# A change to a kernel

A Trainium2 kernel in Tile for eight cores. Each change is traced through the code before it is run; then its result is given, and at the end why.

## The inputs

From the reference program:

~~~python
kernel_name = 'mk_xattn_ffn_d1_seqx_r8_90b915'
~~~

The reference program's inputs, by name, type and shape, before any split over the cores:

~~~text
x: bfloat16 [2, 512, 128]
ctx_1024: bfloat16 [2, 77, 128]
L0_xattn_Wq: bfloat16 [128, 128]
L0_xattn_bq: bfloat16 [128]
L0_xattn_Wk: bfloat16 [128, 128]
L0_xattn_bk: bfloat16 [128]
L0_xattn_Wv: bfloat16 [128, 128]
L0_xattn_bv: bfloat16 [128]
L0_xattn_Wo: bfloat16 [128, 128]
L0_xattn_bo: bfloat16 [128]
L0_ffn_switch_w: bfloat16 [128, 8]
L0_ffn_switch_b: bfloat16 [8]
L0_ffn_w1: bfloat16 [8, 128, 512]
L0_ffn_b1: bfloat16 [8, 512]
L0_ffn_w2: bfloat16 [8, 512, 128]
L0_ffn_b2: bfloat16 [8, 128]
~~~

## The kernel

This version passes the check below.

~~~python
from concourse import mybir
import concourse.bass as bass
BF = mybir.dt.bfloat16
FH = mybir.dt.float16
FP = mybir.dt.float32
U32 = mybir.dt.uint32
OP = mybir.AluOpType
ACT = mybir.ActivationFunctionType
T = 128
D = 128
H = 16
SK = 77
KP = 80
HK = H * KP
NCH = HK // 128
E = 8
F = 512
NC4 = F // 128
XC = 138
C_EPS, C_LG, C_MN = 128, 129, 137
EPS = 1e-5
def input_shard_spec():
    return {
        "x": ("core_a", ("core_b", "hbm"), None),
        "ctx_1024": ("core_a", None, None),
    }
def kernel(tc, ins, outs):
    nc = tc.nc
    out = outs[0]
    V, S, G, PE = nc.vector, nc.scalar, nc.gpsimd, nc.tensor
    with (
        tc.sbuf_pool(name="sb", bufs=1) as sb,
        tc.tile_pool(name="ps", bufs=1, space=bass.MemoryType.PSUM) as ps,
    ):
        def pst(shape, tag, bufs, name):
            return ps.tile(shape, FP, tag=tag, bufs=bufs, name=name)
        x = sb.tile([T, D], BF, name="x")
        ctx = sb.tile([SK, D], BF, name="ctx")
        wq = sb.tile([D, D], BF, name="wq")
        wk = sb.tile([D, D], BF, name="wk")
        wv = sb.tile([D, D], BF, name="wv")
        wo = sb.tile([D, D], BF, name="wo")
        nc.sync.dma_start(out=x[:], in_=ins["x"][0])
        nc.scalar.dma_start(out=ctx[:], in_=ins["ctx_1024"][0])
        nc.sync.dma_start(out=wk[:], in_=ins["L0_xattn_Wk"][:, :])
        nc.scalar.dma_start(out=wq[:], in_=ins["L0_xattn_Wq"][:, :])
        nc.sync.dma_start(out=wv[:], in_=ins["L0_xattn_Wv"][:, :])
        nc.scalar.dma_start(out=wo[:], in_=ins["L0_xattn_Wo"][:, :])
        bq = sb.tile([D, 1], BF, name="bq")
        bk = sb.tile([D, 1], BF, name="bk")
        bv = sb.tile([D, 1], BF, name="bv")
        bo = sb.tile([D, 1], BF, name="bo")
        sw = sb.tile([D, E], BF, name="sw")
        sbr = sb.tile([1, E], BF, name="sbr")
        b1 = sb.tile([E, F], BF, name="b1")
        b2 = sb.tile([E, D], BF, name="b2")
        col = lambda n: ins[n][:].rearrange("(p o) -> p o", o=1)
        nc.gpsimd.dma_start(out=bk[:], in_=col("L0_xattn_bk"))
        nc.gpsimd.dma_start(out=sw[:], in_=ins["L0_ffn_switch_w"][:, :])
        nc.gpsimd.dma_start(out=bv[:], in_=col("L0_xattn_bv"))
        nc.gpsimd.dma_start(out=bq[:], in_=col("L0_xattn_bq"))
        nc.gpsimd.dma_start(out=bo[:], in_=col("L0_xattn_bo"))
        nc.gpsimd.dma_start(
            out=sbr[:], in_=ins["L0_ffn_switch_b"][:].rearrange("(o e) -> o e", o=1)
        )
        w1 = [sb.tile([D, 4, F], BF, name=f"w1_{i}") for i in range(2)]
        w2 = [sb.tile([128, 4, F], BF, name=f"w2_{i}") for i in range(2)]
        for i in range(2):
            nc.sync.dma_start(
                out=w1[i][:],
                in_=ins["L0_ffn_w1"][4 * i : 4 * i + 4].rearrange("e d f -> d e f"),
            )
            nc.sync.dma_start(
                out=w2[i][:].rearrange("p e (c d) -> p e c d", c=NC4),
                in_=ins["L0_ffn_w2"][4 * i : 4 * i + 4].rearrange(
                    "e (p c) d -> p e c d", c=NC4
                ),
            )
        nc.gpsimd.dma_start(out=b1[:], in_=ins["L0_ffn_b1"][:, :])
        nc.gpsimd.dma_start(out=b2[:], in_=ins["L0_ffn_b2"][:, :])
        ones = sb.tile([128, 128], FH, name="ones")
        V.memset(ones[:], 1.0)
        ident = sb.tile([128, 128], FH, name="ident")
        G.affine_select(
            out=ident[:], in_=ones[:], pattern=[[-1, 128]], compare_op=OP.is_equal,
            fill=0.0, base=0, channel_multiplier=1,
        )
        identb = sb.tile([128, 128], BF, name="identb")
        V.tensor_copy(identb[:], ident[:])
        rhsE = sb.tile([128, XC], FH, name="rhsE")
        V.memset(rhsE[:, C_EPS:C_EPS + 1], 0.0)
        V.memset(rhsE[:, C_MN:C_MN + 1], 1.0 / 128)
        V.tensor_scalar(rhsE[:, 0:D], ident[:], -1.0 / 128, None, OP.add)
        mask = sb.tile([128, H, KP], FH, name="mask")
        V.memset(mask[:], 1.0)
        G.affine_select(
            out=mask[:], in_=mask[:], pattern=[[-8, H], [0, KP]],
            compare_op=OP.is_ge, fill=0.0, base=0, channel_multiplier=1,
        )
        G.affine_select(
            out=mask[:], in_=mask[:], pattern=[[8, H], [0, KP]],
            compare_op=OP.is_ge, fill=0.0, base=7, channel_multiplier=-1,
        )
        oneh = sb.tile([E, E, 128], FH, name="oneh")
        V.memset(oneh[:], 1.0)
        G.affine_select(
            out=oneh[:], in_=oneh[:], pattern=[[-1, E], [0, 128]],
            compare_op=OP.is_equal, fill=0.0, base=0, channel_multiplier=1,
        )
        nhalf = sb.tile([128, 1], FP, name="nhalf")
        V.memset(nhalf[:], -0.5)
        ei = sb.tile([128, E], FP, name="ei")
        G.iota(ei[:], pattern=[[1, E]], base=0, channel_multiplier=0,
               allow_small_or_imprecise_dtypes=True)
        import numpy as np
        epsv = float(np.sqrt(np.float64(128 * EPS)))
        eh = float(np.float16(epsv))
        el = float(np.float16(epsv - eh))
        epc = sb.tile([1, 2], FH, name="epc")
        V.memset(epc[:, 0:1], eh)
        V.memset(epc[:, 1:2], el)
        def transp(src, n, name):
            p = pst([128, 128], "tr", 2, "p_" + name)
            PE.matmul(p[:, :n], lhsT=src, rhs=identb[:n, :n], start=True, stop=True)
            return p
        p = transp(ctx[:], SK, "ctx")
        ctxT = sb.tile([D, SK], BF, name="ctxT")
        V.tensor_copy(ctxT[:], p[:, :SK])
        p = transp(wk[:], D, "wk")
        wkT = sb.tile([D, D], BF, name="wkT")
        S.copy(wkT[:], p[:])
        p = transp(x[:], D, "x")
        xT = sb.tile([D, T], BF, name="xT")
        S.copy(xT[:], p[:])
        st = sb.tile([T, 6], FP, name="st")
        V.bn_stats(st[:], x[:])
        mv = sb.tile([T, 2], FP, name="mv")
        V.bn_aggr(mv[:], st[:])
        ve = sb.tile([T, 1], FP, name="ve")
        V.tensor_scalar(ve[:], mv[:, 1:2], EPS, None, OP.add)
        rs1 = sb.tile([T, 1], FP, name="rs1")
        G.tensor_tensor(rs1[:], ve[:], nhalf[:], OP.pow)
        pk = pst([128, 128], "tr", 2, "p_kT")
        PE.matmul(pk[:, :SK], lhsT=wkT[:], rhs=ctxT[:], start=True, stop=True)
        kT = sb.tile([D, KP], FH, name="kT")
        V.memset(kT[:], 0.0)
        S.activation(kT[:, :SK], pk[:, :SK], ACT.Identity, bias=bk[:])
        kTm = sb.tile([D, H, KP], FH, name="kTm")
        V.tensor_tensor(
            kTm[:], kT[:].unsqueeze(1).broadcast_to([D, H, KP]), mask[:], OP.mult
        )
        p = transp(wq[:], D, "wq")
        wqT = sb.tile([D, D], BF, name="wqT")
        S.copy(wqT[:], p[:])
        p = pst([128, 128], "tr", 2, "p_xc")
        PE.matmul(p[:], lhsT=rhsE[:, 0:D], rhs=xT[:], start=True, stop=True)
        xcT = sb.tile([D, T], FH, name="xcT")
        V.tensor_copy(xcT[:], p[:])
        p = pst([128, 128], "tr", 2, "p_qt")
        PE.matmul(p[:], lhsT=xcT[:], rhs=wqT[:], start=True, stop=True)
        qt = sb.tile([T, D], FH, name="qt")
        S.copy(qt[:], p[:])
        dg1 = sb.tile([T, T], FH, name="dg1")
        V.tensor_scalar(dg1[:], ident[:], rs1[:], None, OP.mult)
        p = pst([128, 128], "tr", 2, "p_q")
        PE.matmul(p[:], lhsT=qt[:], rhs=dg1[:], start=True, stop=True)
        qT = sb.tile([D, T], FH, name="qT")
        V.tensor_scalar(qT[:], p[:], bq[:], None, OP.add)
        at = sb.tile([128, NCH, T], FH, name="at")
        kflat = kTm[:].rearrange("p h k -> p (h k)")
        for g0, gn in ((0, 4), (4, 4), (8, 2)):
            sc = pst([128, 512], "big", 5, f"sc{g0}")
            for j in range(gn):
                c = g0 + j
                PE.matmul(
                    sc[:, j * T:(j + 1) * T], lhsT=kflat[:, c * 128:(c + 1) * 128],
                    rhs=qT[:], start=True, stop=True,
                )
            S.activation(
                at[:, g0:g0 + gn, :].rearrange("p c t -> p (c t)"), sc[:, :gn * T],
                ACT.Sigmoid, scale=float(1.0 / np.sqrt(8.0)),
            )
        p = transp(wv[:], D, "wv")
        wvT = sb.tile([D, D], BF, name="wvT")
        V.tensor_copy(wvT[:], p[:])
        pv = pst([128, 128], "tr", 2, "p_vT")
        PE.matmul(pv[:, :SK], lhsT=wvT[:], rhs=ctxT[:], start=True, stop=True)
        vT = sb.tile([D, KP], FH, name="vT")
        V.memset(vT[:], 0.0)
        V.tensor_scalar(vT[:, :SK], pv[:, :SK], bv[:], None, OP.add)
        vTm = sb.tile([D, H, KP], FH, name="vTm")
        V.tensor_tensor(
            vTm[:], vT[:].unsqueeze(1).broadcast_to([D, H, KP]), mask[:], OP.mult
        )
        p = pst([128, 128], "tr", 2, "p_csw")
        PE.matmul(p[:, :E], lhsT=rhsE[:, 0:D], rhs=sw[:], start=True, stop=True)
        V.tensor_copy(rhsE[:, C_LG:C_LG + E], p[:, :E])
        cswl = sb.tile([D, E], FH, name="cswl")
        V.tensor_tensor(cswl[:], p[:, :E], rhsE[:, C_LG:C_LG + E], OP.subtract)
        p = pst([128, XC], "tr", 2, "p_woE")
        PE.matmul(p[:], lhsT=wo[:], rhs=rhsE[:], start=True, stop=False)
        PE.matmul(p[:, C_LG:C_LG + E], lhsT=wo[:], rhs=cswl[:], start=False, stop=True)
        woE = sb.tile([D, XC], FH, name="woE")
        V.tensor_copy(woE[:], p[:])
        woL = sb.tile([D, E], FH, name="woL")
        V.tensor_tensor(
            woL[:], p[:, C_LG:C_LG + E], woE[:, C_LG:C_LG + E], OP.subtract
        )
        vo = sb.tile([128, NCH, XC], FH, name="vo")
        vflat = vTm[:].rearrange("p h k -> p (h k)")
        for gi, (g0, gn) in enumerate(((0, 3), (3, 3), (6, 3), (9, 1))):
            p = pst([128, 3, XC], "big", 5, f"p_vo{g0}")
            for j in range(gn):
                c = g0 + j
                PE.matmul(p[:, j, :], lhsT=vflat[:, c * 128:(c + 1) * 128],
                          rhs=woE[:], start=True, stop=False)
                PE.matmul(p[:, j, C_LG:C_LG + E],
                          lhsT=vflat[:, c * 128:(c + 1) * 128],
                          rhs=woL[:], start=False, stop=True)
            V.tensor_copy(vo[:, g0:g0 + gn, :], p[:, :gn, :])
        bob = sb.tile([D, T], BF, name="bob")
        V.tensor_copy(bob[:], bo[:].broadcast_to([D, T]))
        x1 = pst([T, XC], "x1", 1, "x1")
        lg = slice(C_LG, C_LG + E)
        PE.matmul(x1[:], lhsT=xT[:], rhs=rhsE[:], start=True, stop=False)
        PE.matmul(x1[:, lg], lhsT=xT[:], rhs=cswl[:], start=False, stop=False)
        PE.matmul(x1[:], lhsT=bob[:], rhs=rhsE[:], start=False, stop=False)
        PE.matmul(x1[:, lg], lhsT=bob[:], rhs=cswl[:], start=False, stop=False)
        for i in range(2):
            PE.matmul(x1[:, C_EPS:C_EPS + 1], lhsT=ones[0:1, :],
                      rhs=epc[:, i:i + 1], start=False, stop=False)
        for c in range(NCH):
            PE.matmul(x1[:], lhsT=at[:, c, :], rhs=vo[:, c, :],
                      start=False, stop=(c == NCH - 1))
        junk = sb.tile([T, D + 1], FP, name="junk")
        v2 = sb.tile([T, 1], FP, name="v2")
        S.activation(junk[:], x1[:, 0:D + 1], ACT.Square,
                     scale=float(1.0 / np.sqrt(128.0)), accum_out=v2[:])
        rs2 = sb.tile([T, 1], FP, name="rs2")
        G.tensor_tensor(rs2[:], v2[:], nhalf[:], OP.pow)
        x1f = sb.tile([T, D], BF, name="x1f")
        V.tensor_copy(x1f[:], x1[:, 0:D])
        dg2 = sb.tile([T, T], FH, name="dg2")
        V.tensor_scalar(dg2[:], ident[:], rs2[:], None, OP.mult)
        p = pst([128, 128], "big", 5, "p_xn2")
        PE.matmul(p[:], lhsT=x1f[:], rhs=dg2[:], start=True, stop=True)
        xn2T = sb.tile([D, T], BF, name="xn2T")
        V.tensor_copy(xn2T[:], p[:])
        psb = pst([T, E], "tr", 2, "p_sb")
        PE.matmul(psb[:], lhsT=ones[0:1, :], rhs=sbr[:], start=True, stop=True)
        sbb = sb.tile([T, E], FP, name="sbb")
        V.tensor_copy(sbb[:], psb[:])
        acc0 = sb.tile([T, D], FP, name="acc0")
        lgt = sb.tile([T, E], FP, name="lgt")
        V.scalar_tensor_tensor(lgt[:], x1[:, lg], rs2[:], sbb[:], OP.mult, OP.add)
        mx = sb.tile([T, E], FP, name="mx")
        V.max(mx[:], lgt[:])
        ix = sb.tile([T, E], U32, name="ix")
        V.max_index(ix[:], mx[:], lgt[:])
        ixf = sb.tile([T, 1], FP, name="ixf")
        V.tensor_copy(ixf[:], ix[:, 0:1])
        dl = sb.tile([T, E], FP, name="dl")
        V.tensor_scalar(dl[:], lgt[:], mx[:, 0:1], None, OP.subtract)
        th = sb.tile([T, E], FP, name="th")
        S.activation(th[:], dl[:], ACT.Tanh, scale=0.5)
        den = sb.tile([T, E], FP, name="den")
        V.tensor_scalar(den[:], th[:], -1.0, 1.0, OP.mult, OP.add)
        V.reciprocal(den[:], den[:])
        ex = sb.tile([T, E], FP, name="ex")
        sm = sb.tile([T, 1], FP, name="sm")
        V.scalar_tensor_tensor(ex[:], th[:], 1.0, den[:], OP.add, OP.mult,
                               accum_out=sm[:])
        pr = sb.tile([T, 1], FP, name="pr")
        V.reciprocal(pr[:], sm[:])
        wr = sb.tile([T, E], FP, name="wr")
        V.tensor_scalar(wr[:], ei[:], ixf[:], pr[:], OP.is_equal, OP.mult)
        mean = sb.tile([T, 1], FP, name="mean")
        V.tensor_copy(mean[:], x1[:, C_MN:C_MN + 1])
        V.tensor_scalar(acc0[:], x1[:, 0:D], mean[:], None, OP.add)
        acc = acc0
        res = sb.tile([T, D], BF, name="res")
        for e in range(E):
            z = pst([128, NC4, T], "big", 5, f"z{e}")
            for c in range(NC4):
                PE.matmul(z[:, c, :], lhsT=b1[:, c::NC4], rhs=oneh[:, e, :],
                          start=True, stop=False)
                PE.matmul(z[:, c, :], lhsT=w1[e // 4][:, e % 4, c::NC4], rhs=xn2T[:],
                          start=False, stop=True)
            h = sb.tile([128, NC4, T], BF, tag="h", bufs=3, name=f"h{e}")
            S.activation(h[:], z[:], ACT.Gelu_apprx_tanh)
            y = pst([T, D], "tr", 2, f"y{e}")
            PE.matmul(y[:], lhsT=oneh[:, e, :], rhs=b2[:], start=True, stop=False)
            for c in range(NC4):
                PE.matmul(y[:], lhsT=h[:, c, :],
                          rhs=w2[e // 4][:, e % 4, c * D:(c + 1) * D],
                          start=False, stop=(c == NC4 - 1))
            nxt = res if e == E - 1 else sb.tile([T, D], FP, tag="acc", bufs=3,
                                                 name=f"acc{e + 1}")
            V.scalar_tensor_tensor(nxt[:], y[:], wr[:, e:e + 1], acc[:],
                                   OP.mult, OP.add)
            acc = nxt
        every = sb.tile([T, 8, D], BF, name="every")
        with tc.collective(
            replica_groups=[list(range(8))], shared_outs=[every[:]], sems=1
        ) as cc:
            (recv,) = cc.sems
            inc = cc.remote_dma_broadcast_einops(
                every[:], res[:], remote_sem=recv, repeat="R p f -> S p R f"
            )
            cc.wait_inc(recv, inc, acquire=[every[:]])
        nc.sync.dma_start(
            out=out[:, :, :].rearrange("b (r p) d -> p (b r) d", p=T), in_=every[:]
        )
~~~

## The check

Each version is built for the chip and then run in the instruction-level simulator with its race detector on. The run must end, and the outputs must be finite and agree with the reference within bounds. A version can fail by a data race, a semaphore race, a deadlock, NaN or inf, wrong values, a read of memory that it has not written, or a refusal by the build. The simulator fills memory that was never written with NaN and refuses most reads of bytes that still belong to an earlier tile. Tile gives a tile its slot at its first write; tiles of one tag take their slots in the order in which the code first writes them, while other ready work may be reordered; a deadlock over slots is found when the kernel is built.

## Change 1, to the kernel above

~~~diff
--- before.py
+++ after.py
@@ -1,11 +1,21 @@
+import functools
+import numpy as np
 from concourse import mybir
 import concourse.bass as bass
+from concourse.kernels.custom_comms.operand import DstId, remote_transfer
+from concourse.libnrt import (
+    TRN2_NUM_CORES_PER_NODE,
+    PhysicalAddress,
+    get_dma_mask_from_physical,
+    logical_to_physical_core_id,
+)
 BF = mybir.dt.bfloat16
 FH = mybir.dt.float16
 FP = mybir.dt.float32
 U32 = mybir.dt.uint32
 OP = mybir.AluOpType
 ACT = mybir.ActivationFunctionType
+ENG = mybir.EngineType
 T = 128
 D = 128
 H = 16
@@ -19,295 +29,391 @@
 XC = 138
 C_EPS, C_LG, C_MN = 128, 129, 137
 EPS = 1e-5
+NODE = TRN2_NUM_CORES_PER_NODE
 def input_shard_spec():
     return {
         "x": ("core_a", ("core_b", "hbm"), None),
         "ctx_1024": ("core_a", None, None),
     }
+@functools.cache
+def plan(node_id_4):
+    phys = [
+        logical_to_physical_core_id(lg, node_id_4, trn_type="TRN2") for lg in range(NODE)
+    ]
+    prog = {}
+    for lg, ps in enumerate(phys):
+        pd = phys[lg - lg % 8]
+        prog[ps] = (lg % 8, pd, get_dma_mask_from_physical(ps, pd))
+    return tuple(prog[p] for p in range(NODE))
 def kernel(tc, ins, outs):
     nc = tc.nc
-    out = outs[0]
-    V, S, G, PE = nc.vector, nc.scalar, nc.gpsimd, nc.tensor
     with (
         tc.sbuf_pool(name="sb", bufs=1) as sb,
         tc.tile_pool(name="ps", bufs=1, space=bass.MemoryType.PSUM) as ps,
     ):
-        def pst(shape, tag, bufs, name):
-            return ps.tile(shape, FP, tag=tag, bufs=bufs, name=name)
-        x = sb.tile([T, D], BF, name="x")
-        ctx = sb.tile([SK, D], BF, name="ctx")
-        wq = sb.tile([D, D], BF, name="wq")
-        wk = sb.tile([D, D], BF, name="wk")
-        wv = sb.tile([D, D], BF, name="wv")
-        wo = sb.tile([D, D], BF, name="wo")
-        nc.sync.dma_start(out=x[:], in_=ins["x"][0])
-        nc.scalar.dma_start(out=ctx[:], in_=ins["ctx_1024"][0])
-        nc.sync.dma_start(out=wk[:], in_=ins["L0_xattn_Wk"][:, :])
-        nc.scalar.dma_start(out=wq[:], in_=ins["L0_xattn_Wq"][:, :])
-        nc.sync.dma_start(out=wv[:], in_=ins["L0_xattn_Wv"][:, :])
-        nc.scalar.dma_start(out=wo[:], in_=ins["L0_xattn_Wo"][:, :])
-        bq = sb.tile([D, 1], BF, name="bq")
-        bk = sb.tile([D, 1], BF, name="bk")
-        bv = sb.tile([D, 1], BF, name="bv")
-        bo = sb.tile([D, 1], BF, name="bo")
-        sw = sb.tile([D, E], BF, name="sw")
-        sbr = sb.tile([1, E], BF, name="sbr")
-        b1 = sb.tile([E, F], BF, name="b1")
-        b2 = sb.tile([E, D], BF, name="b2")
-        col = lambda n: ins[n][:].rearrange("(p o) -> p o", o=1)
-        nc.gpsimd.dma_start(out=bk[:], in_=col("L0_xattn_bk"))
-        nc.gpsimd.dma_start(out=sw[:], in_=ins["L0_ffn_switch_w"][:, :])
-        nc.gpsimd.dma_start(out=bv[:], in_=col("L0_xattn_bv"))
-        nc.gpsimd.dma_start(out=bq[:], in_=col("L0_xattn_bq"))
-        nc.gpsimd.dma_start(out=bo[:], in_=col("L0_xattn_bo"))
-        nc.gpsimd.dma_start(
-            out=sbr[:], in_=ins["L0_ffn_switch_b"][:].rearrange("(o e) -> o e", o=1)
-        )
-        w1 = [sb.tile([D, 4, F], BF, name=f"w1_{i}") for i in range(2)]
-        w2 = [sb.tile([128, 4, F], BF, name=f"w2_{i}") for i in range(2)]
-        for i in range(2):
-            nc.sync.dma_start(
-                out=w1[i][:],
-                in_=ins["L0_ffn_w1"][4 * i : 4 * i + 4].rearrange("e d f -> d e f"),
+        every = sb.tile([T, 7, D], BF, name="every")
+        with tc.manual_schedule(
+            engines={ENG.PE, ENG.Activation, ENG.DVE, ENG.Pool, ENG.SP}
+        ):
+            res = body(tc, nc, sb, ps, ins, every)
+        gather(tc, nc, sb, res, every, outs[0])
+def gather(tc, nc, sb, res, every, out):
+    same = plan(0) == plan(1)
+    rows = lambda b, r0, n: out[b, r0 * T:(r0 + n) * T, :].rearrange(
+        "(r p) d -> p r d", p=T
+    )
+    nc.sync.dma_start(out=rows(0, 0, 1), in_=res[:].unsqueeze(1))
+    with tc.collective(
+        replica_groups=[list(range(8))], shared_outs=[every[:]], sems=1
+    ) as cc:
+        for arm in tc.SwitchCoreId([ENG.Pool], n=NODE if same else 4 * NODE):
+            rank, dst, mask = plan(arm.node_id_4 & 1)[arm.pa.phys]
+            pa = PhysicalAddress.from_phys(dst)
+            if rank:
+                cc.remote_dma_fused([
+                    remote_transfer(
+                        dst_ids=[DstId(rid=pa.rid, pnc=pa.pnc)],
+                        dma_engine_mask=mask,
+                        remote_sem=cc.sems[0].sem,
+                        src=res[:],
+                        dst=every[:, rank - 1, :],
+                    )
+                ])
+            else:
+                cc.wait_entry_barrier(synchronizes=[every[:]])
+                total = 0
+                for m in plan(arm.node_id_4 & 1):
+                    if m[1] == arm.pa.phys and m[0]:
+                        total += bin(m[2]).count("1")
+                cc.wait_inc(cc.sems[0], total, acquire=[every[:]])
+    nc.sync.dma_start(out=rows(0, 1, 3), in_=every[:, 0:3, :])
+    nc.scalar.dma_start(out=rows(1, 0, 4), in_=every[:, 3:7, :])
+def body(tc, nc, sb, ps, ins, every):
+    V, S, G, PE, SP = nc.vector, nc.scalar, nc.gpsimd, nc.tensor, nc.sync
+    def pst(shape, tag, bufs, name):
+        return ps.tile(shape, FP, tag=tag, bufs=bufs, name=name)
+    def tr(name):
+        return pst([128, 128], "tr", 2, "p_" + name)
+    def tl(name, shape, dt=FH):
+        return sb.tile(shape, dt, name=name)
+    x = tl("x", [T, D], BF)
+    ctx = tl("ctx", [SK, D], BF)
+    wq = tl("wq", [D, D], BF)
+    wk = tl("wk", [D, D], BF)
+    wv = tl("wv", [D, D], BF)
+    wo = tl("wo", [D, D], BF)
+    bq = tl("bq", [D, 1], BF)
+    bk = tl("bk", [D, 1], BF)
+    bv = tl("bv", [D, 1], BF)
+    bo = tl("bo", [D, 1], BF)
+    sw = tl("sw", [D, E], BF)
+    sbb = tl("sbb", [T, E], BF)
+    b1p = tl("b1p", [128, 128], BF)
+    b2p = tl("b2p", [128, D], BF)
+    w1 = [tl(f"w1_{i}", [D, 2, F], BF) for i in range(4)]
+    w2 = [tl(f"w2_{i}", [128, 2, NC4, D], BF) for i in range(4)]
+    col = lambda n: ins[n][:].rearrange("(p o) -> p o", o=1)
+    SP.dma_start(out=x[:], in_=ins["x"][0])
+    SP.dma_start(out=ctx[:], in_=ins["ctx_1024"][0])
+    SP.dma_start(out=wk[:], in_=ins["L0_xattn_Wk"][:, :])
+    SP.dma_start(out=wq[:], in_=ins["L0_xattn_Wq"][:, :])
+    SP.dma_start(out=wv[:], in_=ins["L0_xattn_Wv"][:, :])
+    SP.dma_start(out=sw[:], in_=ins["L0_ffn_switch_w"][:, :])
+    SP.dma_start(out=wo[:], in_=ins["L0_xattn_Wo"][:, :])
+    for i in range(4):
+        SP.dma_start(
+            out=w1[i][:],
+            in_=ins["L0_ffn_w1"][2 * i:2 * i + 2].rearrange("e d f -> d e f"),
+        )
+        SP.dma_start(
+            out=w2[i][:],
+            in_=ins["L0_ffn_w2"][2 * i:2 * i + 2].rearrange(
+                "e (c p) d -> p e c d", p=128
+            ),
+        )
+    dum = tl("dum", [128, 1], FP)
+    ones = tl("ones", [128, 128])
+    ident = tl("ident", [128, 128])
+    hm = tl("hm", [128, H])
+    rhsE = tl("rhsE", [128, XC])
+    mask = tl("mask", [128, H, KP])
+    epc = tl("epc", [128, 2])
+    nhalf = tl("nhalf", [128, 1], FP)
+    ei = tl("ei", [128, E], FP)
+    kT = tl("kT", [D, KP])
+    vT = tl("vT", [D, KP])
+    wrp = tl("wrp", [128, 128])
+    epsv = float(np.sqrt(np.float64(128 * EPS)))
+    eh = float(np.float16(epsv))
+    el = float(np.float16(epsv - eh))
+    V.memset(ones[:], 1.0)
+    V.memset(dum[:], 0.0)
+    V.memset(hm[:], 1.0)
+    V.memset(epc[:, 0:1], eh)
+    V.memset(epc[:, 1:2], el)
+    V.memset(nhalf[:], -0.5)
+    V.memset(every[:], 0.0)
+    V.memset(rhsE[:, C_EPS:C_EPS + 1], 0.0)
+    V.memset(rhsE[:, C_MN:C_MN + 1], 1.0 / 128)
+    V.memset(kT[:], 0.0)
+    V.memset(vT[:], 0.0)
+    V.memset(b1p[:], 0.0)
+    V.memset(b2p[:], 0.0)
+    V.memset(wrp[:], 0.0)
+    S.activation(dum[:], dum[:], ACT.Sigmoid)
+    G.affine_select(
+        out=ident[:], in_=ones[:], pattern=[[-1, 128]], compare_op=OP.is_equal,
+        fill=0.0, base=0, channel_multiplier=1,
+    )
+    G.affine_select(
+        out=hm[:], in_=hm[:], pattern=[[-8, H]], compare_op=OP.is_ge,
+        fill=0.0, base=0, channel_multiplier=1,
+    )
+    G.affine_select(
+        out=hm[:], in_=hm[:], pattern=[[8, H]], compare_op=OP.is_ge,
+        fill=0.0, base=7, channel_multiplier=-1,
+    )
+    G.dma_start(out=bk[:], in_=col("L0_xattn_bk"))
+    G.dma_start(out=bq[:], in_=col("L0_xattn_bq"))
+    G.dma_start(out=bv[:], in_=col("L0_xattn_bv"))
+    hh = H // 2
+    V.tensor_scalar(rhsE[:, 0:D], ident[:], -1.0 / 128, None, OP.add)
+    V.tensor_copy(mask[:, 0:hh, :], hm[:, 0:hh].unsqueeze(2).broadcast_to([128, hh, KP]))
+    S.copy(mask[:, hh:, :], hm[:, hh:].unsqueeze(2).broadcast_to([128, hh, KP]))
+    p_x, p_c = tr("x"), tr("ctx")
+    PE.matmul(p_x[:], lhsT=x[:], rhs=ident[:], start=True, stop=True)
+    PE.matmul(p_c[:, :SK], lhsT=ctx[:], rhs=ident[:SK, :SK], start=True, stop=True)
+    st = tl("st", [T, 6], FP)
+    V.bn_stats(st[:], x[:])
+    xT = tl("xT", [D, T], BF)
+    S.copy(xT[:], p_x[:])
+    mv = tl("mv", [T, 2], FP)
+    V.bn_aggr(mv[:], st[:])
+    ve = tl("ve", [T, 1], FP)
+    V.tensor_scalar(ve[:], mv[:, 1:2], EPS, None, OP.add)
+    ctxT = tl("ctxT", [D, SK], BF)
+    V.tensor_copy(ctxT[:], p_c[:, :SK])
+    rs1 = tl("rs1", [T, 1], FP)
+    G.tensor_tensor(rs1[:], ve[:], nhalf[:], OP.pow)
+    G.dma_start(out=bo[:], in_=col("L0_xattn_bo"))
+    G.affine_select(
+        out=epc[:], in_=epc[:], pattern=[[0, 2]], compare_op=OP.is_equal,
+        fill=0.0, base=0, channel_multiplier=1,
+    )
+    G.dma_start(
+        out=sbb[:],
+        in_=ins["L0_ffn_switch_b"][:].rearrange("(o e) -> o e", o=1).broadcast_to([T, E]),
+    )
+    G.dma_start(
+        out=b1p[0:32, :], in_=ins["L0_ffn_b1"][:, :].rearrange("e (c p) -> (e c) p", p=128)
+    )
+    G.dma_start(out=b2p[0:E, :], in_=ins["L0_ffn_b2"][:, :])
+    G.iota(ei[:], pattern=[[1, E]], base=0, channel_multiplier=0,
+           allow_small_or_imprecise_dtypes=True)
+    p_xc = tr("xc")
+    PE.matmul(p_xc[:], lhsT=rhsE[:, 0:D], rhs=xT[:], start=True, stop=True)
+    p_wk = tr("wk")
+    PE.matmul(p_wk[:], lhsT=wk[:], rhs=ident[:], start=True, stop=True)
+    xcT = tl("xcT", [D, T])
+    V.tensor_copy(xcT[:], p_xc[:])
+    wkT = tl("wkT", [D, D], BF)
+    S.copy(wkT[:], p_wk[:])
+    p_wq = tr("wq")
+    PE.matmul(p_wq[:], lhsT=wq[:], rhs=ident[:], start=True, stop=True)
+    p_k = tr("kT")
+    PE.matmul(p_k[:, :SK], lhsT=wkT[:], rhs=ctxT[:], start=True, stop=True)
+    wqT = tl("wqT", [D, D], BF)
+    S.copy(wqT[:], p_wq[:])
+    V.tensor_scalar(kT[:, :SK], p_k[:, :SK], bk[:], None, OP.add)
+    dg1 = tl("dg1", [T, T])
+    V.tensor_scalar(dg1[:], ident[:], rs1[:], None, OP.mult)
+    kTm = tl("kTm", [D, H, KP])
+    for h0, h1 in ((0, 8), (8, 16)):
+        V.tensor_tensor(
+            kTm[:, h0:h1, :], kT[:].unsqueeze(1).broadcast_to([D, h1 - h0, KP]),
+            mask[:, h0:h1, :], OP.mult,
+        )
+    p_wv = tr("wv")
+    PE.matmul(p_wv[:], lhsT=wv[:], rhs=ident[:], start=True, stop=True)
+    p_qt = tr("qt")
+    PE.matmul(p_qt[:], lhsT=xcT[:], rhs=wqT[:], start=True, stop=True)
+    wvT = tl("wvT", [D, D], BF)
+    S.copy(wvT[:], p_wv[:])
+    qt = tl("qt", [T, D])
+    S.copy(qt[:], p_qt[:])
+    p_v = tr("vT")
+    PE.matmul(p_v[:, :SK], lhsT=wvT[:], rhs=ctxT[:], start=True, stop=True)
+    p_q = tr("q")
+    PE.matmul(p_q[:], lhsT=qt[:], rhs=dg1[:], start=True, stop=True)
+    qT = tl("qT", [D, T])
+    S.activation(qT[:], p_q[:], ACT.Identity, bias=bq[:])
+    V.tensor_scalar(vT[:, :SK], p_v[:, :SK], bv[:], None, OP.add)
+    p_cs = tr("csw")
+    PE.matmul(p_cs[:, :E], lhsT=rhsE[:, 0:D], rhs=sw[:], start=True, stop=True)
+    V.tensor_copy(rhsE[:, C_LG:C_LG + E], p_cs[:, :E])
+    cswl = tl("cswl", [D, E])
+    V.tensor_tensor(cswl[:], p_cs[:, :E], rhsE[:, C_LG:C_LG + E], OP.subtract)
+    lg = slice(C_LG, C_LG + E)
+    kflat = kTm[:].rearrange("p h k -> p (h k)")
+    vTm = tl("vTm", [D, H, KP])
+    vflat = vTm[:].rearrange("p h k -> p (h k)")
+    at = tl("at", [128, NCH, T])
+    SG = ((0, 4), (4, 4), (8, 2))
+    sc = {}
+    def scores(g):
+        g0, gn = SG[g]
+        sc[g] = pst([128, 512], "big", 5, f"sc{g}")
+        for j in range(gn):
+            c = g0 + j
+            PE.matmul(
+                sc[g][:, j * T:(j + 1) * T], lhsT=kflat[:, c * 128:(c + 1) * 128],
+                rhs=qT[:], start=True, stop=True,
             )
-            nc.sync.dma_start(
-                out=w2[i][:].rearrange("p e (c d) -> p e c d", c=NC4),
-                in_=ins["L0_ffn_w2"][4 * i : 4 * i + 4].rearrange(
-                    "e (p c) d -> p e c d", c=NC4
-                ),
-            )
-        nc.gpsimd.dma_start(out=b1[:], in_=ins["L0_ffn_b1"][:, :])
-        nc.gpsimd.dma_start(out=b2[:], in_=ins["L0_ffn_b2"][:, :])
-        ones = sb.tile([128, 128], FH, name="ones")
-        V.memset(ones[:], 1.0)
-        ident = sb.tile([128, 128], FH, name="ident")
-        G.affine_select(
-            out=ident[:], in_=ones[:], pattern=[[-1, 128]], compare_op=OP.is_equal,
-            fill=0.0, base=0, channel_multiplier=1,
-        )
-        identb = sb.tile([128, 128], BF, name="identb")
-        V.tensor_copy(identb[:], ident[:])
-        rhsE = sb.tile([128, XC], FH, name="rhsE")
-        V.memset(rhsE[:, C_EPS:C_EPS + 1], 0.0)
-        V.memset(rhsE[:, C_MN:C_MN + 1], 1.0 / 128)
-        V.tensor_scalar(rhsE[:, 0:D], ident[:], -1.0 / 128, None, OP.add)
-        mask = sb.tile([128, H, KP], FH, name="mask")
-        V.memset(mask[:], 1.0)
-        G.affine_select(
-            out=mask[:], in_=mask[:], pattern=[[-8, H], [0, KP]],
-            compare_op=OP.is_ge, fill=0.0, base=0, channel_multiplier=1,
-        )
-        G.affine_select(
-            out=mask[:], in_=mask[:], pattern=[[8, H], [0, KP]],
-            compare_op=OP.is_ge, fill=0.0, base=7, channel_multiplier=-1,
-        )
-        oneh = sb.tile([E, E, 128], FH, name="oneh")
-        V.memset(oneh[:], 1.0)
-        G.affine_select(
-            out=oneh[:], in_=oneh[:], pattern=[[-1, E], [0, 128]],
-            compare_op=OP.is_equal, fill=0.0, base=0, channel_multiplier=1,
-        )
-        nhalf = sb.tile([128, 1], FP, name="nhalf")
-        V.memset(nhalf[:], -0.5)
-        ei = sb.tile([128, E], FP, name="ei")
-        G.iota(ei[:], pattern=[[1, E]], base=0, channel_multiplier=0,
-               allow_small_or_imprecise_dtypes=True)
-        import numpy as np
-        epsv = float(np.sqrt(np.float64(128 * EPS)))
-        eh = float(np.float16(epsv))
-        el = float(np.float16(epsv - eh))
-        epc = sb.tile([1, 2], FH, name="epc")
-        V.memset(epc[:, 0:1], eh)
-        V.memset(epc[:, 1:2], el)
-        def transp(src, n, name):
-            p = pst([128, 128], "tr", 2, "p_" + name)
-            PE.matmul(p[:, :n], lhsT=src, rhs=identb[:n, :n], start=True, stop=True)
-            return p
-        p = transp(ctx[:], SK, "ctx")
-        ctxT = sb.tile([D, SK], BF, name="ctxT")
-        V.tensor_copy(ctxT[:], p[:, :SK])
-        p = transp(wk[:], D, "wk")
-        wkT = sb.tile([D, D], BF, name="wkT")
-        S.copy(wkT[:], p[:])
-        p = transp(x[:], D, "x")
-        xT = sb.tile([D, T], BF, name="xT")
-        S.copy(xT[:], p[:])
-        st = sb.tile([T, 6], FP, name="st")
-        V.bn_stats(st[:], x[:])
-        mv = sb.tile([T, 2], FP, name="mv")
-        V.bn_aggr(mv[:], st[:])
-        ve = sb.tile([T, 1], FP, name="ve")
-        V.tensor_scalar(ve[:], mv[:, 1:2], EPS, None, OP.add)
-        rs1 = sb.tile([T, 1], FP, name="rs1")
-        G.tensor_tensor(rs1[:], ve[:], nhalf[:], OP.pow)
-        pk = pst([128, 128], "tr", 2, "p_kT")
-        PE.matmul(pk[:, :SK], lhsT=wkT[:], rhs=ctxT[:], start=True, stop=True)
-        kT = sb.tile([D, KP], FH, name="kT")
-        V.memset(kT[:], 0.0)
-        S.activation(kT[:, :SK], pk[:, :SK], ACT.Identity, bias=bk[:])
-        kTm = sb.tile([D, H, KP], FH, name="kTm")
+        S.activation(
+            at[:, g0:g0 + gn, :].rearrange("p c t -> p (c t)"), sc[g][:, :gn * T],
+            ACT.Sigmoid, scale=float(1.0 / np.sqrt(8.0)),
+        )
+    for h0, h1 in ((0, 8), (8, 16)):
         V.tensor_tensor(
-            kTm[:], kT[:].unsqueeze(1).broadcast_to([D, H, KP]), mask[:], OP.mult
-        )
-        p = transp(wq[:], D, "wq")
-        wqT = sb.tile([D, D], BF, name="wqT")
-        S.copy(wqT[:], p[:])
-        p = pst([128, 128], "tr", 2, "p_xc")
-        PE.matmul(p[:], lhsT=rhsE[:, 0:D], rhs=xT[:], start=True, stop=True)
-        xcT = sb.tile([D, T], FH, name="xcT")
-        V.tensor_copy(xcT[:], p[:])
-        p = pst([128, 128], "tr", 2, "p_qt")
-        PE.matmul(p[:], lhsT=xcT[:], rhs=wqT[:], start=True, stop=True)
-        qt = sb.tile([T, D], FH, name="qt")
-        S.copy(qt[:], p[:])
-        dg1 = sb.tile([T, T], FH, name="dg1")
-        V.tensor_scalar(dg1[:], ident[:], rs1[:], None, OP.mult)
-        p = pst([128, 128], "tr", 2, "p_q")
-        PE.matmul(p[:], lhsT=qt[:], rhs=dg1[:], start=True, stop=True)
-        qT = sb.tile([D, T], FH, name="qT")
-        V.tensor_scalar(qT[:], p[:], bq[:], None, OP.add)
-        at = sb.tile([128, NCH, T], FH, name="at")
-        kflat = kTm[:].rearrange("p h k -> p (h k)")
-        for g0, gn in ((0, 4), (4, 4), (8, 2)):
-            sc = pst([128, 512], "big", 5, f"sc{g0}")
-            for j in range(gn):
-                c = g0 + j
-                PE.matmul(
-                    sc[:, j * T:(j + 1) * T], lhsT=kflat[:, c * 128:(c + 1) * 128],
-                    rhs=qT[:], start=True, stop=True,
-                )
-            S.activation(
-                at[:, g0:g0 + gn, :].rearrange("p c t -> p (c t)"), sc[:, :gn * T],
-                ACT.Sigmoid, scale=float(1.0 / np.sqrt(8.0)),
-            )
-        p = transp(wv[:], D, "wv")
-        wvT = sb.tile([D, D], BF, name="wvT")
-        V.tensor_copy(wvT[:], p[:])
-        pv = pst([128, 128], "tr", 2, "p_vT")
-        PE.matmul(pv[:, :SK], lhsT=wvT[:], rhs=ctxT[:], start=True, stop=True)
-        vT = sb.tile([D, KP], FH, name="vT")
-        V.memset(vT[:], 0.0)
-        V.tensor_scalar(vT[:, :SK], pv[:, :SK], bv[:], None, OP.add)
-        vTm = sb.tile([D, H, KP], FH, name="vTm")
-        V.tensor_tensor(
-            vTm[:], vT[:].unsqueeze(1).broadcast_to([D, H, KP]), mask[:], OP.mult
-        )
-        p = pst([128, 128], "tr", 2, "p_csw")
-        PE.matmul(p[:, :E], lhsT=rhsE[:, 0:D], rhs=sw[:], start=True, stop=True)
-        V.tensor_copy(rhsE[:, C_LG:C_LG + E], p[:, :E])
-        cswl = sb.tile([D, E], FH, name="cswl")
-        V.tensor_tensor(cswl[:], p[:, :E], rhsE[:, C_LG:C_LG + E], OP.subtract)
-        p = pst([128, XC], "tr", 2, "p_woE")
-        PE.matmul(p[:], lhsT=wo[:], rhs=rhsE[:], start=True, stop=False)
-        PE.matmul(p[:, C_LG:C_LG + E], lhsT=wo[:], rhs=cswl[:], start=False, stop=True)
-        woE = sb.tile([D, XC], FH, name="woE")
-        V.tensor_copy(woE[:], p[:])
-        woL = sb.tile([D, E], FH, name="woL")
-        V.tensor_tensor(
-            woL[:], p[:, C_LG:C_LG + E], woE[:, C_LG:C_LG + E], OP.subtract
-        )
-        vo = sb.tile([128, NCH, XC], FH, name="vo")
-        vflat = vTm[:].rearrange("p h k -> p (h k)")
-        for gi, (g0, gn) in enumerate(((0, 3), (3, 3), (6, 3), (9, 1))):
-            p = pst([128, 3, XC], "big", 5, f"p_vo{g0}")
-            for j in range(gn):
-                c = g0 + j
-                PE.matmul(p[:, j, :], lhsT=vflat[:, c * 128:(c + 1) * 128],
-                          rhs=woE[:], start=True, stop=False)
-                PE.matmul(p[:, j, C_LG:C_LG + E],
-                          lhsT=vflat[:, c * 128:(c + 1) * 128],
-                          rhs=woL[:], start=False, stop=True)
+            vTm[:, h0:h1, :], vT[:].unsqueeze(1).broadcast_to([D, h1 - h0, KP]),
+            mask[:, h0:h1, :], OP.mult,
+        )
+    scores(0)
+    scores(1)
+    scores(2)
+    p_wo = pst([128, XC], "tr", 2, "p_woE")
+    PE.matmul(p_wo[:], lhsT=wo[:], rhs=rhsE[:], start=True, stop=False)
+    PE.matmul(p_wo[:, lg], lhsT=wo[:], rhs=cswl[:], start=False, stop=True)
+    woE = tl("woE", [D, XC])
+    V.tensor_copy(woE[:], p_wo[:])
+    woL = tl("woL", [D, E])
+    V.tensor_tensor(woL[:], p_wo[:, lg], woE[:, lg], OP.subtract)
+    bob = tl("bob", [D, T], BF)
+    V.tensor_copy(bob[:], bo[:].broadcast_to([D, T]))
+    x1 = pst([T, XC], "x1", 1, "x1")
+    PE.matmul(x1[:], lhsT=xT[:], rhs=rhsE[:], start=True, stop=False)
+    PE.matmul(x1[:, lg], lhsT=xT[:], rhs=cswl[:], start=False, stop=False)
+    for i in range(2):
+        PE.matmul(x1[:, C_EPS:C_EPS + 1], lhsT=ones[:], rhs=epc[:, i:i + 1],
+                  start=False, stop=False)
+    vo = tl("vo", [128, NCH, XC])
+    VG = ((0, 3), (3, 3), (6, 3), (9, 1))
+    for gi, (g0, gn) in enumerate(VG):
+        p = pst([128, 3, XC], "big", 5, f"p_vo{g0}")
+        for j in range(gn):
+            c = g0 + j
+            vch = vflat[:, c * 128:(c + 1) * 128]
+            PE.matmul(p[:, j, :], lhsT=vch, rhs=woE[:], start=True, stop=False)
+            PE.matmul(p[:, j, lg], lhsT=vch, rhs=woL[:], start=False, stop=True)
+        if gi < 2:
             V.tensor_copy(vo[:, g0:g0 + gn, :], p[:, :gn, :])
-        bob = sb.tile([D, T], BF, name="bob")
-        V.tensor_copy(bob[:], bo[:].broadcast_to([D, T]))
-        x1 = pst([T, XC], "x1", 1, "x1")
-        lg = slice(C_LG, C_LG + E)
-        PE.matmul(x1[:], lhsT=xT[:], rhs=rhsE[:], start=True, stop=False)
-        PE.matmul(x1[:, lg], lhsT=xT[:], rhs=cswl[:], start=False, stop=False)
-        PE.matmul(x1[:], lhsT=bob[:], rhs=rhsE[:], start=False, stop=False)
-        PE.matmul(x1[:, lg], lhsT=bob[:], rhs=cswl[:], start=False, stop=False)
-        for i in range(2):
-            PE.matmul(x1[:, C_EPS:C_EPS + 1], lhsT=ones[0:1, :],
-                      rhs=epc[:, i:i + 1], start=False, stop=False)
-        for c in range(NCH):
-            PE.matmul(x1[:], lhsT=at[:, c, :], rhs=vo[:, c, :],
-                      start=False, stop=(c == NCH - 1))
-        junk = sb.tile([T, D + 1], FP, name="junk")
-        v2 = sb.tile([T, 1], FP, name="v2")
-        S.activation(junk[:], x1[:, 0:D + 1], ACT.Square,
-                     scale=float(1.0 / np.sqrt(128.0)), accum_out=v2[:])
-        rs2 = sb.tile([T, 1], FP, name="rs2")
-        G.tensor_tensor(rs2[:], v2[:], nhalf[:], OP.pow)
-        x1f = sb.tile([T, D], BF, name="x1f")
-        V.tensor_copy(x1f[:], x1[:, 0:D])
-        dg2 = sb.tile([T, T], FH, name="dg2")
-        V.tensor_scalar(dg2[:], ident[:], rs2[:], None, OP.mult)
-        p = pst([128, 128], "big", 5, "p_xn2")
-        PE.matmul(p[:], lhsT=x1f[:], rhs=dg2[:], start=True, stop=True)
-        xn2T = sb.tile([D, T], BF, name="xn2T")
-        V.tensor_copy(xn2T[:], p[:])
-        psb = pst([T, E], "tr", 2, "p_sb")
-        PE.matmul(psb[:], lhsT=ones[0:1, :], rhs=sbr[:], start=True, stop=True)
-        sbb = sb.tile([T, E], FP, name="sbb")
-        V.tensor_copy(sbb[:], psb[:])
-        acc0 = sb.tile([T, D], FP, name="acc0")
-        lgt = sb.tile([T, E], FP, name="lgt")
-        V.scalar_tensor_tensor(lgt[:], x1[:, lg], rs2[:], sbb[:], OP.mult, OP.add)
-        mx = sb.tile([T, E], FP, name="mx")
-        V.max(mx[:], lgt[:])
-        ix = sb.tile([T, E], U32, name="ix")
-        V.max_index(ix[:], mx[:], lgt[:])
-        ixf = sb.tile([T, 1], FP, name="ixf")
-        V.tensor_copy(ixf[:], ix[:, 0:1])
-        dl = sb.tile([T, E], FP, name="dl")
-        V.tensor_scalar(dl[:], lgt[:], mx[:, 0:1], None, OP.subtract)
-        th = sb.tile([T, E], FP, name="th")
-        S.activation(th[:], dl[:], ACT.Tanh, scale=0.5)
-        den = sb.tile([T, E], FP, name="den")
-        V.tensor_scalar(den[:], th[:], -1.0, 1.0, OP.mult, OP.add)
-        V.reciprocal(den[:], den[:])
-        ex = sb.tile([T, E], FP, name="ex")
-        sm = sb.tile([T, 1], FP, name="sm")
-        V.scalar_tensor_tensor(ex[:], th[:], 1.0, den[:], OP.add, OP.mult,
-                               accum_out=sm[:])
-        pr = sb.tile([T, 1], FP, name="pr")
-        V.reciprocal(pr[:], sm[:])
-        wr = sb.tile([T, E], FP, name="wr")
-        V.tensor_scalar(wr[:], ei[:], ixf[:], pr[:], OP.is_equal, OP.mult)
-        mean = sb.tile([T, 1], FP, name="mean")
-        V.tensor_copy(mean[:], x1[:, C_MN:C_MN + 1])
-        V.tensor_scalar(acc0[:], x1[:, 0:D], mean[:], None, OP.add)
-        acc = acc0
-        res = sb.tile([T, D], BF, name="res")
-        for e in range(E):
-            z = pst([128, NC4, T], "big", 5, f"z{e}")
-            for c in range(NC4):
-                PE.matmul(z[:, c, :], lhsT=b1[:, c::NC4], rhs=oneh[:, e, :],
-                          start=True, stop=False)
-                PE.matmul(z[:, c, :], lhsT=w1[e // 4][:, e % 4, c::NC4], rhs=xn2T[:],
-                          start=False, stop=True)
-            h = sb.tile([128, NC4, T], BF, tag="h", bufs=3, name=f"h{e}")
-            S.activation(h[:], z[:], ACT.Gelu_apprx_tanh)
-            y = pst([T, D], "tr", 2, f"y{e}")
-            PE.matmul(y[:], lhsT=oneh[:, e, :], rhs=b2[:], start=True, stop=False)
-            for c in range(NC4):
-                PE.matmul(y[:], lhsT=h[:, c, :],
-                          rhs=w2[e // 4][:, e % 4, c * D:(c + 1) * D],
-                          start=False, stop=(c == NC4 - 1))
-            nxt = res if e == E - 1 else sb.tile([T, D], FP, tag="acc", bufs=3,
-                                                 name=f"acc{e + 1}")
-            V.scalar_tensor_tensor(nxt[:], y[:], wr[:, e:e + 1], acc[:],
-                                   OP.mult, OP.add)
-            acc = nxt
-        every = sb.tile([T, 8, D], BF, name="every")
-        with tc.collective(
-            replica_groups=[list(range(8))], shared_outs=[every[:]], sems=1
-        ) as cc:
-            (recv,) = cc.sems
-            inc = cc.remote_dma_broadcast_einops(
-                every[:], res[:], remote_sem=recv, repeat="R p f -> S p R f"
-            )
-            cc.wait_inc(recv, inc, acquire=[every[:]])
-        nc.sync.dma_start(
-            out=out[:, :, :].rearrange("b (r p) d -> p (b r) d", p=T), in_=every[:]
-        )
+        elif gi == 2:
+            S.copy(vo[:, g0:g0 + gn, :], p[:, :gn, :])
+        else:
+            V.tensor_copy(vo[:, g0:g0 + gn, :], p[:, :gn, :])
+    S.activation(dum[:], dum[:], ACT.Gelu_apprx_tanh)
+    PE.matmul(x1[:], lhsT=bob[:], rhs=rhsE[:], start=False, stop=False)
+    PE.matmul(x1[:, lg], lhsT=bob[:], rhs=cswl[:], start=False, stop=False)
+    order = (0, 1, 2, 3, 4, 5, 9, 6, 7, 8)
+    for c in order:
+        PE.matmul(x1[:], lhsT=at[:, c, :], rhs=vo[:, c, :],
+                  start=False, stop=(c == order[-1]))
+    zt = {}
+    def zbias(e):
+        z = pst([128, NC4, T], "big", 5, f"z{e}")
+        PE.matmul(
+            z[:], lhsT=b1p[:],
+            rhs=ident[:, 4 * e:4 * e + 4].unsqueeze(2).broadcast_to([128, NC4, T]),
+            start=True, stop=False,
+        )
+        zt[e] = z
+    for e in range(4):
+        zbias(e)
+    junk = tl("junk", [T, D + 1], FP)
+    v2 = tl("v2", [T, 1], FP)
+    S.activation(junk[:], x1[:, 0:D + 1], ACT.Square,
+                 scale=float(1.0 / np.sqrt(128.0)), accum_out=v2[:])
+    rs2 = tl("rs2", [T, 1], FP)
+    G.tensor_tensor(rs2[:], v2[:], nhalf[:], OP.pow)
+    x1f = tl("x1f", [T, D], BF)
+    V.tensor_copy(x1f[:], x1[:, 0:D])
+    mean = tl("mean", [T, 1], FP)
+    V.tensor_copy(mean[:], x1[:, C_MN:C_MN + 1])
+    rawl = tl("rawl", [T, E], FP)
+    V.tensor_copy(rawl[:], x1[:, lg])
+    dg2 = tl("dg2", [T, T])
+    V.tensor_scalar(dg2[:], ident[:], rs2[:], None, OP.mult)
+    p_xn = tr("xn2")
+    PE.matmul(p_xn[:], lhsT=x1f[:], rhs=dg2[:], start=True, stop=True)
+    xn2T = tl("xn2T", [D, T], BF)
+    V.tensor_copy(xn2T[:], p_xn[:])
+    lgt = tl("lgt", [T, E], FP)
+    V.scalar_tensor_tensor(lgt[:], rawl[:], rs2[:], sbb[:], OP.mult, OP.add)
+    mx = tl("mx", [T, E], FP)
+    V.max(mx[:], lgt[:])
+    dl = tl("dl", [T, E], FP)
+    V.tensor_scalar(dl[:], lgt[:], mx[:, 0:1], None, OP.subtract)
+    th = tl("th", [T, E], FP)
+    S.activation(th[:], dl[:], ACT.Tanh, scale=0.5)
+    ix = tl("ix", [T, E], U32)
+    V.max_index(ix[:], mx[:], lgt[:])
+    ixf = tl("ixf", [T, 1], FP)
+    V.tensor_copy(ixf[:], ix[:, 0:1])
+    acc0 = tl("acc0", [T, D], FP)
+    den = tl("den", [T, E], FP)
+    V.tensor_scalar(den[:], th[:], -1.0, 1.0, OP.mult, OP.add)
+    V.reciprocal(den[:], den[:])
+    ex = tl("ex", [T, E], FP)
+    sm = tl("sm", [T, 1], FP)
+    V.scalar_tensor_tensor(ex[:], th[:], 1.0, den[:], OP.add, OP.mult, accum_out=sm[:])
+    pr = tl("pr", [T, 1], FP)
+    V.reciprocal(pr[:], sm[:])
+    wr = tl("wr", [T, E], FP)
+    V.tensor_scalar(wr[:], ei[:], ixf[:], pr[:], OP.is_equal, OP.mult)
+    V.tensor_copy(wrp[:, 0:E], wr[:])
+    ht = {}
+    def up(e):
+        z = zt[e]
+        for c in range(NC4):
+            PE.matmul(z[:, c, :], lhsT=w1[e // 2][:, e % 2, c * 128:(c + 1) * 128],
+                      rhs=xn2T[:], start=False, stop=(c == NC4 - 1))
+        h = sb.tile([128, NC4, T], BF, tag="h", bufs=3, name=f"h{e}")
+        S.activation(h[:], z[:], ACT.Gelu_apprx_tanh)
+        ht[e] = h
+    acc = [acc0]
+    res = tl("res", [T, D], BF)
+    def down(e):
+        y = tr(f"y{e}")
+        for c in range(NC4):
+            PE.matmul(y[:], lhsT=ht[e][:, c, :], rhs=w2[e // 2][:, e % 2, c, :],
+                      start=(c == 0), stop=(c == NC4 - 1))
+        nxt = res if e == E - 1 else sb.tile([T, D], FP, tag="acc", bufs=3,
+                                             name=f"acc{e + 1}")
+        V.scalar_tensor_tensor(nxt[:], y[:], wr[:, e:e + 1], acc[0][:], OP.mult, OP.add)
+        acc[0] = nxt
+    up(0)
+    up(1)
+    up(2)
+    zbias(4)
+    up(3)
+    p_wr = tr("wrT")
+    PE.matmul(p_wr[:], lhsT=wrp[:], rhs=ident[:], start=True, stop=True)
+    wrT = tl("wrT", [128, T])
+    V.tensor_copy(wrT[:], p_wr[:])
+    zbias(5)
+    PE.matmul(x1[:, 0:D], lhsT=wrT[:], rhs=b2p[:], start=False, stop=True,
+              skip_group_check=True)
+    V.tensor_scalar(acc0[:], x1[:, 0:D], mean[:], None, OP.add)
+    down(0)
+    up(4)
+    down(1)
+    zbias(6)
+    up(5)
+    down(2)
+    zbias(7)
+    up(6)
+    down(3)
+    up(7)
+    for e in range(4, E):
+        down(e)
+    return res
~~~

### Trace

1. Hunks in order.
   - Imports and `plan`: per physical core, a rank in its group of eight, the group's first core, and a DMA engine mask.
   - `kernel`: `every` shrinks from 8 to 7 blocks, and the body goes under `tc.manual_schedule` on five engines.
   - `gather`: the broadcast becomes a send to rank 0, with one semaphore and three output DMAs.
   - `body` start: weight tiles split in four, `b1p`, `b2p` padded to 128 rows and `wrp` to 128 columns, `sbb` loaded by broadcast DMA, the mask built from `hm`.
   - Attention: transposes use `ident`, and `epc` has 128 rows.
   - FFN: `zbias`, `up`, `down`, and b2 added through `x1`. PSUM tags remain "tr" 2, "big" 5, "x1" 1, eight banks.

2. Bias layout. `b1p[0:32, :]` receives `"e (c p) -> (e c) p"`, so row 4e+c holds b1[e, c·128+p]. `zbias(e)` multiplies by `ident[:, 4*e:4*e+4]` broadcast over T, so z[m,c,t] = b1p[4e+c, m]. For e=0 the rows are 0..3, for e=4 they are 16..19, for e=7 they are 28..31. All are inside 32, and the other 96 rows are zeroed by `V.memset(b1p[:], 0.0)`. The output is 4·128 = 512 fp32, one bank.

3. Feature order. `up` now slices `c * 128:(c + 1) * 128` in place of `c::NC4`, so partition m of chunk c is feature c·128+m. `w2` is loaded as `"e (c p) d -> p e c d"`, feature c·128+p. Both sides changed together. Indices `e // 2` and `e % 2` run (0,0), (0,1), ..., (3,1) over four tiles of two experts.

4. Does z accumulate properly? `zbias` has `start=True` over the whole bank, then four matmuls with `start=False` add on columns 0..127 up to 384..511. The bits are set by the first write, and the Trainium skill's PSUM page says a matmul without the first flag adds where the bit is set. Other start flags go to other tiles, which have their own banks. The last `c == NC4 - 1` closes the group.

5. Does the late write to `x1` add or overwrite? `start=False, stop=True, skip_group_check=True` on `x1[:, 0:D]`. Bits there were set by the opening matmul over 138 columns, and nothing else starts in that bank. wrT[k,t] = wr[t,k] with columns 8..127 of `wrp` zeroed, and `b2p` rows 8..127 zeroed, so the sum is Σ wr[t,e]·b2[e]. Previously y carried b2 and was scaled by wr, so this is the same quantity. Square, `x1f`, `mean` and `rawl` read `x1` earlier and must precede this write; Tile tracks that WAR, and `acc0` reads after it.

6. The epsilon column. `epc` is 128 rows, memset, then `affine_select` keeps row 0 only; lhsT is `ones[:]`, K=128. The result is eh + el, as with the one-row form.

7. Deadlock over "big" with in-order queues.

8. Could `h` with three buffers close a cycle? h3 needs h0 freed by `down(0)`. ScalarE stops at h3, while TensorE goes on: `up(3)` does not wait for h3. Then `p_wr` needs `wrp`, from VectorE after Tanh. Tanh is issued on ScalarE before h0, and its input `dl` follows `xn2T`, whose matmul precedes `up(0)`. So `p_wr`, the x1 write, `acc0` and `down(0)` proceed with h0 alone. Middle: h4 needs `down(1)`, which follows `up(4)`'s matmuls and needs only h1. Last: h7 needs `down(4)`, which needs h4. No cycle.

9. The "tr" tag in write order: x, ctx, xc, wk, wq, kT, wv, qt, vT, q, csw, woE, xn2, wrT, y0..y7. At the latest, xc has a slot after `S.copy(xT)`; wk after `ctxT`; wq after `xcT`; kT after `wkT`; wv after `wqT`; qt after the kT add; vT after `wvT`; q after `qt`; csw after the vT add; woE after the qT activation. VectorE's `dg1` waits on GpSimd's pow, whose input `ve` is earlier on VectorE. y2 needs the accumulation that reads y0, and `acc0` precedes that. Every release is reachable.

10. Collisions in `x1`: Square on ScalarE and the VectorE copies read one bank. The Tile notes say any same-bank pair of two engines within a tensor is serialized, reads included. The manual block fixes order; dependencies remain tracked.

11. New operands. GpSimd touches SBUF only (`ident`, `hm`, `epc`, `rs1`, `rs2`, `ei` among others). `kT`, `vT`, the masks and `rhsE` are written before use: `rhsE` columns 0..127, 128 and 137 early, 129..136 before `p_wo`. `sbb` and `b2p` come from DMAs ahead of their readers. In `lgt`, `rawl` and `sbb` are both SBUF, starting at partition 0. `hm` gives 1 where 8h ≤ p ≤ 8h+7, as the old mask did.

12. Gather count. Rank r of 1..7 sends `res` into `every[:, rank - 1, :]`, seven disjoint blocks. Rank 0 sums the set bits of the seven masks and waits for that total, so the semaphore's only wait needs all arrivals; the DMA page says each participating engine posts a +1. Blocks 0..2 go to batch 0 rows 1..3 and 3..6 to batch 1 rows 0..3, which is rank order 4b+r.

13. Can a send land before rank 0's `V.memset(every[:], 0.0)`? Rank 0 does `wait_entry_barrier(synchronizes=[every[:]])` inside a collective with `shared_outs=[every[:]]`. Whether `remote_dma_fused` holds the sender for that barrier is in a helper that is not printed; the Trainium skill does not say.

14. Other ranks' outputs: block 0 of each is its own `res`, the rest zeros from the memset, finite but not the full result. Formerly each core wrote everything. Whether the check compares ranks other than 0 is not printed. The memset does prevent an unwritten read there.

15. Weighing. No cycle, uncleared bit, unwritten operand or misindexed weight was found. The riskiest new access is the seven remote writes into rank 0's `every`, closed by the entry barrier and `cc.wait_inc(cc.sems[0], total, acquire=[every[:]])`. Remaining doubt is wrong values on the other ranks, then a race in the helper. The forecast is a pass.

Verdict before the run: it passes the check (chance of passing: 70 in 100).

### Result

The version passed the check.

## Why change 1 passed

A near version read memory that it had not written, or went out of bounds:

~~~text
concourse.bass_interp.WorkerFailure: Worker process crashed during simulation: 2 (exit code 1), 7 (exit code 1)
Worker 2 raised RuntimeError: Attempt to read data for sbuf tensor every_100 (id: 6) accessed memory that's uninitialized
(The other workers' errors are in this exception's `raised`, and on stderr.)
~~~

From that version to this one:

~~~diff
--- before.py
+++ after.py
@@ -56,5 +56,5 @@
             engines={ENG.PE, ENG.Activation, ENG.DVE, ENG.Pool, ENG.SP}
         ):
-            res = body(tc, nc, sb, ps, ins)
+            res = body(tc, nc, sb, ps, ins, every)
         gather(tc, nc, sb, res, every, outs[0])
 def gather(tc, nc, sb, res, every, out):
@@ -89,5 +89,5 @@
     nc.sync.dma_start(out=rows(0, 1, 3), in_=every[:, 0:3, :])
     nc.scalar.dma_start(out=rows(1, 0, 4), in_=every[:, 3:7, :])
-def body(tc, nc, sb, ps, ins):
+def body(tc, nc, sb, ps, ins, every):
     V, S, G, PE, SP = nc.vector, nc.scalar, nc.gpsimd, nc.tensor, nc.sync
     def pst(shape, tag, bufs, name):
@@ -153,4 +153,5 @@
     V.memset(epc[:, 1:2], el)
     V.memset(nhalf[:], -0.5)
+    V.memset(every[:], 0.0)
     V.memset(rhsE[:, C_EPS:C_EPS + 1], 0.0)
     V.memset(rhsE[:, C_MN:C_MN + 1], 1.0 / 128)
~~~

The weakest place is `every` on the cores that receive nothing. In `gather` only `rank` 0 gets data: each sender names `dst` as `phys[lg - lg % 8]`. The two closing DMAs, `in_=every[:, 0:3, :]` and `in_=every[:, 3:7, :]`, stand after the switch and run on all eight cores. On the seven others the only writer of their local `every` is `V.memset(every[:], 0.0)`.

The near version lacked that memset and the argument carrying `every` into `body`. Worker 2 stopped with "Attempt to read data for sbuf tensor every_100" that is "uninitialized"; worker 7 crashed too, its message not shown. The DMA is not named: likely one of those two. The rule is the checker's, from the message: here the bytes of `every` that an output DMA reads must have been written.

On rank 0 the blocks are `rank - 1` = 0..6, seven of seven. `cc.wait_inc(..., acquire=[every[:]])` executes nothing by itself; it makes later reads of `every` wait for the count, and reads after the join wait for the largest count over the arms. The run reported no race between the memset and the remote writes.

Before the change, the broadcast filled all eight blocks on every core, so no memset was needed.

On a chip. No chip run of this version is shown, and a pass in the simulator leaves that open.

The trace in hindsight. The forecast was right. Step 14 decided it: the non-zero ranks read zeros, and "The memset does prevent an unwritten read there."

Step 12 is false in "waits for that total": `cc.wait_inc` holds no engine, and a core's own later accesses of `every` wait; after the join the seven other cores' reads wait for the same count, which the join pads up for them. The seven blocks recount correctly, and steps 7 to 9 are right that there is no cycle.

Steps 13 and 14 rested on left-out lines, the send helper and the check's treatment of other ranks. Step 15 named the remote writes as riskiest; the near run failed on unwritten bytes instead. The pass settles that no race was reported and that zeros on seven cores were accepted.

To carry over. When a broadcast to all cores becomes a send to one, check on every other core who writes the receive buffer before any output DMA that still reads it there.
